# A change to a kernel

A Trainium2 kernel in raw Bass. Each change is traced through the code before it is run; then its result is given, and at the end why.

## The inputs

From the reference program:

~~~python
kernel_name = 'mk_gnn_resnorm_d1_gnn_r8_fce729'
_drawn_inputs = setup_inputs
def setup_inputs(seed: int=0):
    np.random.seed(seed)
    _w = jnp.asarray
    def _rec_inputs():
        import jax
        import jax.numpy as jnp
        _gk = jax.random.key(seed)
        x = -8.776e-05 + 1 * jax.random.normal(jax.random.fold_in(_gk, 1), (6250, 512), jnp.float32)
        _s = jax.random.randint(jax.random.fold_in(_gk, 2), (50000,), 0, 6250, jnp.int32)
        _d = jax.random.randint(jax.random.fold_in(_gk, 3), (50000,), 0, 6250, jnp.int32)
        _loop = jnp.arange(6250, dtype=jnp.int32)
        src = jnp.concatenate([_s, _d, _loop])
        dst = jnp.concatenate([_d, _s, _loop])
        _o = jnp.argsort(dst, stable=True)
        src = src[_o]
        dst = dst[_o]
        return (x, src, dst)
    x, src, dst = _rec_inputs()
    def _L0_gnn_setup():
        import jax, jax.numpy as jnp
        import numpy as np
        N_NODES = 1250
        N_EDGES = 20000
        D_IN = 512
        D_HID = 512
        D_OUT = 512
        def _gcn_norm(edge_index, n_nodes):
            loop = jnp.arange(n_nodes, dtype=edge_index.dtype)
            src = jnp.concatenate([edge_index[0], loop])
            dst = jnp.concatenate([edge_index[1], loop])
            deg = jax.ops.segment_sum(jnp.ones_like(dst, dtype=jnp.float32), dst, num_segments=n_nodes)
            dinv = jnp.where(deg > 0, jax.lax.rsqrt(jnp.maximum(deg, 1.0)), 0.0)
            norm = dinv[src] * dinv[dst]
            return (src, dst, norm)
        def _gcn_conv(x, W, b, src, dst, norm, n_nodes):
            xw = x @ W
            msg = xw[src] * norm[:, None]
            out = jax.ops.segment_sum(msg, dst, num_segments=n_nodes)
            return out + b
        key = jax.random.key(seed)
        ks = jax.random.split(key, 8)
        x = jax.random.normal(ks[0], (N_NODES, D_IN), dtype=jnp.float32)
        edge_index = jax.random.randint(ks[1], (2, N_EDGES), 0, N_NODES, dtype=jnp.int64)
        def glorot(k, fan_in, fan_out):
            s = jnp.sqrt(6.0 / (fan_in + fan_out))
            return jax.random.uniform(k, (fan_in, fan_out), dtype=jnp.float32, minval=-s, maxval=s)
        W1 = glorot(ks[2], D_IN, D_HID)
        W2 = glorot(ks[3], D_HID, D_OUT)
        W3 = glorot(ks[4], D_OUT, D_OUT)
        b1 = jnp.zeros((D_HID,), jnp.float32)
        b2 = jnp.zeros((D_OUT,), jnp.float32)
        b3 = jnp.zeros((D_OUT,), jnp.float32)
        return {'x': x, 'edge_index': edge_index, 'W1': W1, 'b1': b1, 'W2': W2, 'b2': b2, 'W3': W3, 'b3': b3}
    _L0_gnn_all = _L0_gnn_setup()
    _L0_gnn_in = {k: v for k, v in _L0_gnn_all.items() if k in ('W1', 'b1', 'W2', 'b2', 'W3', 'b3')}
    del _L0_gnn_all
    return {'x': x, 'src': src, 'dst': dst, 'L0_gnn_W1': _L0_gnn_in['W1'], 'L0_gnn_b1': _L0_gnn_in['b1'], 'L0_gnn_W2': _L0_gnn_in['W2'], 'L0_gnn_b2': _L0_gnn_in['b2'], 'L0_gnn_W3': _L0_gnn_in['W3'], 'L0_gnn_b3': _L0_gnn_in['b3']}
def setup_inputs(seed=0):
    import zlib
    import numpy as np
    out = dict(_drawn_inputs(seed))
    spreads = {'L0_gnn_b1': (0.0, 0.1), 'L0_gnn_b2': (0.0, 0.1), 'L0_gnn_b3': (0.0, 0.1)}
    factors = {}
    for name, (base, spread) in spreads.items():
        noise = np.random.default_rng([zlib.crc32(name.encode()), seed]).standard_normal(out[name].shape)
        drawn = base * np.exp(spread * noise) if base else spread * noise
        out[name] = jnp.asarray(drawn.astype(out[name].dtype))
    for name, factor in factors.items():
        out[name] = (out[name] * factor).astype(out[name].dtype)
    return out
~~~

## The kernel

This version passes the check below. Parts that the changes do not touch are left out, as marked.

~~~python
from contextlib import ExitStack
import concourse.bass as bass
from concourse import mybir
F32 = mybir.dt.float32
I32 = mybir.dt.int32
F32R = mybir.dt.float32r
BF16 = mybir.dt.bfloat16
U8 = mybir.dt.uint8
ALU = mybir.AluOpType
ACT = mybir.ActivationFunctionType
AX = mybir.AxisListType
P = 128
EPS = 1e-5
LAYERS = 3
# ... lines 15 to 19 left out
CPG = CPW * CPQ
RING_QUADS = 5
STORE_QUADS = 7
DENSE = 17
# ... lines 24 to 31 left out
BLOCK = 4
# ... lines 33 to 45 left out
def gcn_three_layers_resnorm(nc, x, src, dst, W1, b1, W2, b2, W3, b3, out):
    N, D = x.shape
# ... lines 48 to 50 left out
    LAST = N - (TILES - 1) * P
    LIST_STEPS = -(-E // (P * CPS))
# ... lines 53 to 58 left out
    TAIL_ROWS = FULL_ROWS - FULL_BLOCKS * P
    TAIL_EDGES = E - FULL_ROWS * P
    X_BATCH = 4
    LAST_WHOLE = LAST - LAST % 16
    LAST_PARTS = [(0, LAST_WHOLE), (LAST_WHOLE, LAST - LAST_WHOLE)]
# ... lines 64 to 69 stand in the diff
    CPB = GPB * LPG
    MIDS = 2 * P // LOW
    EDGES = E - N
    USED = -(-EDGES // P)
    GROUPS = -(-USED // CPG)
# ... lines 75 to 77 left out
    DENSE_GROUPS, EARLY_GROUPS = dense_groups(DENSE), dense_groups(EARLY_DENSE)
# ... lines 79 to 84 left out
    GROUP = [(layer, own) for layer in range(LAYERS) for own in range(FIRST[layer], GROUPS)]
# ... lines 86 to 88 left out
    GROUP_AT = [sum(layer < l for layer, own in GROUP) for l in range(LAYERS + 1)]
    QUAD_AT = [sum(GROUP[g][0] < l for g, a in QUAD) for l in range(LAYERS + 1)]
    QUADS_TO = [sum(h <= g for h, a in QUAD) for g in range(ALL_GROUPS)]
    LAYER_QUADS = [QUAD_AT[l + 1] - QUAD_AT[l] for l in range(LAYERS)]
    DENSE_QUADS = LAYER_QUADS[1]
    BLOCKS = (TILES - 1) // BLOCK + 1
    UNITS = BLOCKS * DENSE
    WINDOWS = DENSE * P // WINDOW
# ... lines 97 to 111 left out
    UNITS_TO = [0, DENSE_QUADS - 6, DENSE_QUADS - 24]
    LAST_TO = DENSE_QUADS - 3
    RING = STORE_QUADS * CPQ
    LOOP_TILES = TILES - 2
# ... lines 116 to 121 left out
    def unit_quads(layer):
        last = DENSE if layer == LAYERS - 1 else 0
        inner = UNITS - DENSE - last
        return ([-1] * DENSE + [UNITS_FROM + (UNITS_TO[layer] - UNITS_FROM) * k // inner for k in range(inner)]
                + [UNITS_TO[layer] + (LAST_TO - UNITS_TO[layer]) * k // DENSE for k in range(last)])
    UNIT_QUAD = [unit_quads(layer) for layer in range(LAYERS)]
    def load_quads(quads):
        at = [-1] * (BLOCK + 1)
        for b in range(2, BLOCKS):
            free = max(0, quads[(b - 1) * DENSE - 1] + 1)
            at += [free + (quads[b * DENSE] - 3 - free) * k // BLOCK for k in range(BLOCK)]
        return at
# ... lines 134 to 152 left out
    def finish_quads(layer):
        if layer > 0:
            sparse = [(first_quad(layer, LAST_GROUP[t] + 1), 0, t) for t in range(DENSE, LOOP_TILES)]
            return sorted(sparse + [(UNIT_QUAD[layer][UNITS - DENSE + t] + 1, 1, t) for t in range(DENSE)])
        ready = sorted([(first_quad(0, LAST_GROUP[t] + 1) + 2, 0, t) for t in range(EARLY_DENSE, LOOP_TILES)]
                       + [(UNIT0_QUAD[UNITS0 - EARLY_DENSE + t] + 3, 1, t) for t in range(EARLY_DENSE)])
        found, at = [], -2
        for q, late, t in ready:
            at = max(q, at + 2)
            found.append((at, late, t))
        return sorted(found)
    FINISH = [finish_quads(layer) for layer in range(LAYERS)]
    TURN_OF = [{t: k for k, (q, late, t) in enumerate(finish)} for finish in FINISH]
    def finished_at(layer, q):
        return [t for at, late, t in FINISH[layer] if at == q]
# ... lines 168 to 196 left out
    assert all(sorted(t for q, late, t in finish) == list(range(LOOP_TILES)) for finish in FINISH)
    assert all(LAST_GROUP[t] + 1 < GROUPS for t in range(LOOP_TILES)) and window_quad(WINDOWS - 1) < LAYER_QUADS[0] - 1
    assert all(q < LAYER_QUADS[layer] for layer in range(LAYERS) for q, late, t in FINISH[layer]) and EARLY[0] >= DENSE
    assert all(abs(a[0] - b[0]) > 1 for a, b in zip(FINISH[0], FINISH[0][1:])) and len(pair_of(0)) == PAIR and Y0_SLOTS == 2 * PAIR
# ... lines 201 to 205 left out
    y_dram = [nc.dram_tensor(f"y{l}_dram", [TILES * P, D], F32, kind="Internal").ap() for l in range(LAYERS)]
    with ExitStack() as ctx:
        def sb(name, shape, dt):
            return ctx.enter_context(nc.sbuf_tensor(name, shape, dt))
        def sem(name):
            return ctx.enter_context(nc.semaphore(name))
        acc = sb("acc", [P, (TILES + 1) * D], F32)
        kept = sb("kept", [P, 2, COLS], I32)
        src_idx = kept[:, 0, :]
        lo_f = kept[:, 1, :].bitcast(F32)
        idx_stage = sb("idx_stage", [P, CPS], I32)
        mask = sb("mask", [P, 2, GROUPS], F32)
        own_slot = sb("own_slot", [P, 1], F32)
        group_tile = sb("group_tile", [1, GROUPS], I32)
        mask0 = sb("mask0", [P, 2, BOUNDARY], F32)
        first_tiles = sb("first_tiles", [1, BOUNDARY], F32)
        h_sb = sb("h_sb", [P, D], F32)
        ident = sb("ident", [P, P], F32)
        ones = sb("ones", [P, P], F32)
        place_iota = sb("place_iota", [P, P], F32)
        tile_iota = sb("tile_iota", [P, TILES], F32)
        own_place = sb("own_place", [P, 1], F32)
        own_share = sb("own_share", [P, 1], F32)
        own_next = sb("own_next", [P, 1], F32)
        own_room = sb("own_room", [P, 1], F32)
        line_at = sb("line_at", [P, LINE_BLOCKS, PAIRS], F32)
        near_at = sb("near_at", [P, SHARE // NEAR], F32)
        share = sb("share", [P, 4], F32)
        line_idx = sb("line_idx", [P, LINE_BLOCKS, PAIRS], I32)
        tile_first = sb("tile_first", [P, TILES], F32)
        broken = sb("broken", [P, 13], F32)
        unordered = sb("unordered", [1, 1], I32)
# ... lines 238 to 244 stand in the diff
            row_sb = first("row_sb", [P, D], F32)
            y0_words = first("y0_words", [P, 4, D], F32)
            onehot = first("onehot", [P, STORE_QUADS, CPQ, P], F32)
            ring = first("ring", [P, RING, D], F32)
            w2_sb = first("w2_sb", [P, FB, D], F32)
            w123 = first("w123", [P, FB, D], F32)
            bias = first("bias", [P, LAYERS, D], F32)
        y_words = 2 * D
        wide0 = sb("wide0", [P, WIDE0_SLOTS, PAIR * P], F32R)
        y0_rows = sb("y0_rows", [P, 4, D], F32R)
        sb("below_dense", [P, STORE_QUADS * CPQ * P - y_words], F32)
        dense_last = sb("dense_last", [P, y_words], F32R)
        sb("ring_rows", [P, RING_QUADS * CPQ, D], F32)
        dense_first = sb("dense_first", [P, (RING - RING_QUADS * CPQ) * D], F32R)
        x_rows = sb("x_rows", [P, D], F32R)
        wide_a = sb("wide_a", [P, WIDE_SLOTS, D], F32R)
        dense_next = sb("dense_next", [P, 3 * y_words], F32R)
        above_dense = sb("above_dense", [P, D], F32R)
        assert RING - RING_QUADS * CPQ == 2 * (YSLOTS - 4) and WIDE_SLOTS == FB - 1
# ... lines 264 to 269 stand in the diff
        any_onehot = onehot[:, 0:QUADS, :, :].rearrange("p q c n -> p (q c) n")
        tmp = ring[:, 0:CPS, :].rearrange("p c d -> p (c d)")
        cut = [0]
        def carve(words):
# ... lines 274 to 296 left out
        counts_turned = h_sb[0:LIST_GROUPS, 0:2 * P]
        tile_hot = h_sb[0:LIST_GROUPS, 2 * P:2 * P + 2 * TILES].rearrange("g (k t) -> g k t", k=2)
        tile_col = h_sb[0:LIST_GROUPS, 2 * P + 2 * TILES:2 * P + 2 * TILES + 3]
# ... lines 300 to 355 left out
        y0_raw = [y0_words[:, 1, :], y0_words[:, 3, :], w2_sb[:, 2, :], w2_sb[:, 3, :]]
        a0_slots = [src_idx[:, CHUNKS:CHUNKS + PAIR * P // 4].bitcast(U8)]
        assert CHUNKS + PAIR * P // 4 <= COLS
        free_rows = y_rows[(TILES * (LAYERS - 1) - 1 - BLOCK) % YSLOTS]
        last_x = [free_rows[:, 0, :], bias[:, 2, :]]
        last_row = [row_sb, free_rows[:, 1, :]]
# ... lines 362 to 376 left out
        count_iota = row_sb[:, 0:WIDTH]
# ... lines 378 to 393 left out
        ps = ctx.enter_context(nc.psum_tensor("ps", [P, 8, 512], F32))
        ORDER_BANK, TURN_BANK, PRODUCT_BANK, DEG_BANK = 4, 4, 5, 7
        LAST_TURN_BANKS, LAST_PRODUCT_BANK = (4, 6), 2
        LIST_BANK, OWNER_BANK, HIGH_BANK = 2, 7, 0
        X_BANK, BIAS_BANK, IOTA_BANK = 4, 5, 7
# ... lines 399 to 407 left out
        x_spread = sem("x_spread")
# ... lines 409 to 466 left out
        y_ready = sem("y_ready")
        y_stored = sem("y_stored")
        y_early = sem("y_early")
        x_loaded = sem("x_loaded")
# ... lines 471 to 476 stand in the diff
        win_masks = sem("win_masks")
        win_summed = sem("win_summed")
        win_found = sem("win_found")
        win_loaded = sem("win_loaded")
# ... lines 481 to 543 left out
        def is_static(v, value):
            return isinstance(v, int) and v == value
        def node_rows(dram, t, a, rows):
            return dram[bass.ds(P * t + a, rows), :]
        def parts_of(t):
            return LAST_PARTS if is_static(t, TILES - 1) else [(0, P)]
        def parts_done(tiles):
            return 16 * (tiles + (len(LAST_PARTS) - 1 if tiles == TILES else 0))
        def tile_of(t):
            return acc[:, bass.ds(D * t, D)]
        @block.sync
        def _(sp):
# ... lines 556 to 587 left out
            for a, rows in LAST_PARTS:
# ... lines 589 to 594 left out
            def store_last_y0():
                sp.wait_ge(y0_scaled, TILES)
                sp.dma_start(node_rows(y_dram[0], TILES - 1, 0, P), acc[:, (TILES - 1) * D:TILES * D]).then_inc(y0_stored, 16)
            def store(layer, t):
                sp.wait_ge(y_ready, layer * TILES + t + 1)
                sp.dma_start(node_rows(y_dram[layer + 1], t, 0, P), acc[:, bass.ds(D * t, D)]).then_inc(y_stored, 16)
            def load_and_finish(t):
                if not is_static(t, 0):
                    sp.wait_ge(x_spread, t)
                for a, rows in parts_of(t):
                    sp.dma_start(x_sb[a:a + rows, :], node_rows(x, t, a, rows)).then_inc(x_loaded, 16)
                sp.wait_ge(o_ready, t + 1)
                for a, rows in parts_of(t):
                    sp.dma_start(node_rows(out, t, a, rows), row_sb[a:a + rows, :]).then_inc(o_stored, 16)
            def tile_work(layer, t):
                if layer < LAYERS - 1:
# ... lines 611 to 615 left out
            def load_y0(k):
# ... lines 617 to 621 left out
                sp.dma_start(y0_raw[k % Y0_SLOTS], node_rows(y_dram[0], k, 0, P)).then_inc(y0_loaded[k % Y0_SLOTS], 16)
# ... lines 623 to 656 left out
            def load_y(layer, tile):
# ... lines 658 to 660 left out
                sp.dma_start(y_rows[n % YSLOTS][:, 1, :], node_rows(y_dram[layer], source(tile), 0, P)).then_inc(y_loaded[n % YSLOTS], 16)
            def load_last_x():
                sp.wait_ge(dense_done, units_before(LAYERS - 1, BLOCKS - 1))
                sp.wait_ge(bias_spread, LAYERS - 1)
                for k in range(2):
                    t = LOOP_TILES + k
                    for a, rows in parts_of(t):
# ... lines 668 to 683 stand in the diff
                for q in range(LAYER_QUADS[0]):
                    store_a(q)
                    load_dense0(q)
                    for t in finished_at(0, q):
                        store_rows(0, t)
# ... lines 689 to 697 left out
                    sp.wait_ge(dense0_done, UNITS0)
                    load_b3()
                sp.wait_ge(y_early, 16 * BLOCK * layer)
                for k in range(1, BLOCK + 1):
                    load_y(layer, k)
# ... lines 703 to 708 stand in the diff
                for q in range(DENSE_QUADS):
                    for k in range(BLOCK + 1, TILES):
                        if LOAD_QUAD[layer][k] == q:
                            load_y(layer, k)
                    for u in range(DENSE + ASLOTS, UNITS):
                        if UNIT_QUAD[layer][u - ASLOTS] == q:
# ... lines 715 to 721 stand in the diff
                    t = LOOP_TILES + k
                    if layer < LAYERS - 1:
                        store(layer, t)
                    else:
                        sp.wait_ge(o_ready, t + 1)
                        for a, rows in parts_of(t):
                            sp.dma_start(node_rows(out, t, a, rows), last_row[k][a:a + rows, :]).then_inc(o_stored, 16)
            with order_holds(sp):
# ... lines 730 to 736 left out
                for layer in range(LAYERS):
# ... lines 738 to 746 left out
            with sp.Else():
# ... lines 748 to 754 left out
                for layer in range(LAYERS):
                    run_tiles(sp, lambda t: tile_work(layer, t))
            sp.wait_ge(o_stored, parts_done(TILES))
        @block.gpsimd
        def _(pool):
# ... lines 760 to 771 left out
            for row, by, width, base, down in rows:
                pool.iota(row, [[by, width]], base=base, channel_multiplier=down,
# ... lines 774 to 776 left out
            for row, by, width, base, down in rows:
                pool.iota(row, [[by, width]], base=base, channel_multiplier=down,
# ... lines 779 to 789 left out
            def gather(layer, s, rows, done):
                pool.indirect_dma_start(ring[:, s, :], None, y_dram[layer],
                                        bass.IndirectOffsetOnAxis(ap=rows, axis=0)).then_inc(done, 16)
# ... lines 793 to 824 left out
            def gather_any(layer, i):
                turn = pool.to_reg(layer * LIST_STEPS + 1 + i)
                rows_stored(layer)
                pool.wait_ge(any_staged, turn)
# ... lines 829 to 851 left out
        def _(pe):
# ... lines 853 to 895 left out
            at = [0]
# ... lines 897 to 987 left out
            def turn_done_tile(t):
                turn = TURN_OF[0][t]
# ... lines 990 to 994 left out
                if turn > 0:
                    pe.wait_ge(turn_copied, turn)
                    pe.wait_ge(h_ready, turn)
# ... lines 998 to 1086 left out
            def first_layer():
                for q in range(LAYER_QUADS[0]):
# ... lines 1089 to 1097 left out
                    for t in finished_at(0, q + 1):
                        turn_done_tile(t)
                    for t in finished_at(0, q):
                        multiply_tile(TURN_OF[0][t], TURN_BANK)
# ... lines 1102 to 1106 left out
            def last_tiles(layer):
# ... lines 1108 to 1112 left out
                pe.wait_ge(h_ready, LOOP_TILES)
                for j in range(2):
                    rows = tile_of(LOOP_TILES + j)
# ... lines 1116 to 1118 left out
                for j in range(2):
                    pe.wait_ge(turn_copied, LOOP_TILES + j + 1)
# ... lines 1121 to 1134 left out
            with order_holds(pe):
# ... lines 1136 to 1140 left out
                for layer in range(LAYERS):
# ... lines 1142 to 1146 left out
            with pe.Else():
                at[0] = FB
# ... lines 1149 to 1159 left out
                for layer in range(LAYERS):
# ... lines 1161 to 1166 left out
        def _(act):
            act.wait_ge(consts_ready, CONSTS)
            act.copy(iota_ps, place_iota[:, :]).then_inc(iota_spread, 1)
            act.wait_ge(edges_turned, 1)
            act.copy(dst_f, turned[:, 0:COLS]).then_inc(dst_ready, 1)
# ... lines 1172 to 1174 left out
            def copy_weights(a, b):
                for k in range(a, b):
                    act.wait_ge(w_step, k + 1)
                    act.copy(dests[k], ps[:, 5 + k % 2, :]).then_inc(w_copied, 1)
            copy_weights(0, FB)
            act.wait_ge(deg_counted, COUNTS)
            act.copy(counts.rearrange("p (b n) -> p b n", b=COUNTS),
# ... lines 1182 to 1184 left out
            act.copy(counts_turned, ps[0:LIST_GROUPS, GROUP_BANK, 256:512]).then_inc(counts_ready, 1)
            def root():
                act.wait_ge(deg_ready, 1)
                act.activation(deg[:, 1, :], deg[:, 0, :], ACT.Sqrt).then_inc(sqrt_done, 1)
            def scale_x(t):
                act.activation(tile_of(t), tile_of(t), ACT.Copy, scale=dinv[:, t:t + 1]).then_inc(y0_scaled, 1)
            def stage_rows(t):
                if not is_static(t, 0):
                    act.wait_ge(tile_turned, t)
                act.activation(row_sb[:, :], tile_of(t), ACT.Copy).then_inc(tile_staged, 1)
            def keep_turned(t):
                act.wait_ge(tile_turned, t + 1)
                if not is_static(t, 0):
                    act.wait_ge(tile_multiplied, t)
                act.activation(turned_sb, ps[:, TURN_BANK, :], ACT.Copy).then_inc(turn_copied, 1)
            def scale_rows(layer, t, h=h_sb, turn=None):
                act.wait_ge(h_ready, (layer * TILES + 1) + (t if turn is None else turn))
                act.activation(tile_of(t), h[:, :], ACT.Copy, scale=dinv[:, bass.ds(t, 1)]).then_inc(y_ready, 1)
            def spread_bias(layer):
                if layer > 0:
                    if layer == LAYERS - 1:
                        act.wait_ge(b3_loaded, 16)
                    act.copy(ps[:, BIAS_BANK, :], bias[:, layer, :]).then_inc(bias_spread, 1)
            def spread_x(t):
                act.wait_ge(x_loaded, parts_done(TILES) if is_static(t, TILES - 1) else 16 * t + 16)
                if not is_static(t, 0):
                    act.wait_ge(ln_step, LN_STEPS * t + (2 - LN_STEPS))
                act.copy(ps[:, X_BANK, :], x_sb).then_inc(x_spread, 1)
# ... lines 1213 to 1218 stand in the diff
                    stage_rows(t)
                    keep_turned(t)
                if layer < LAYERS - 1:
                    scale_rows(layer, t)
                else:
                    spread_x(t)
                    std(t)
            def copy_slots(g):
# ... lines 1227 to 1230 left out
                act.copy(slots[0:rows, g % 2, :], ps[0:rows, g % BANKS, :]).then_inc(slots_copied, 1)
            def keep_windows(windows):
                for w in windows:
# ... lines 1234 to 1237 left out
                    act.copy(a_tiles[t % 2].rearrange("p (s n) -> p s n", n=P)[:, :, WINDOW * k:WINDOW * (k + 1)],
                             ps[:, BUILD_BANK, 0:WIDTH].rearrange("p (s n) -> p s n", n=WINDOW)).then_inc(win_kept, 1)
            def high_part(layer, tile):
# ... lines 1241 to 1245 left out
                act.copy(y_parts[n % YSLOTS][:, 0, :],
                         y_rows[n % YSLOTS][:, 1, :] if tile > 0 else tile_of(source(0))).then_inc(high_ready, 1)
            def high0(k):
# ... lines 1249 to 1251 left out
                act.copy(y0_high[k % Y0_SLOTS], y0_raw[k % Y0_SLOTS]).then_inc(high0_ready, 1)
            def widen_a0(u):
# ... lines 1254 to 1257 left out
                act.copy(wide0[:, u % WIDE0_SLOTS, 0:width], a0_slots[u % A0_SLOTS][:, 0:width]).then_inc(a0_ready, 1)
            def widen_a(layer, u):
# ... lines 1260 to 1264 left out
                act.copy(wide_a[:, n % WIDE_SLOTS, 0:width], a_slots[n % ASLOTS][:, 0:width]).then_inc(a_ready, 1)
            def dense_layer(layer):
                if layer == 1:
                    for k in range(2):
                        act.wait_ge(a_stored[k], 16 * ((DENSE + 1 - k) // 2))
                    act.wait_ge(tile_multiplied, TILES)
                high_part(layer, 0)
                for u in units_at(layer, -1):
# ... lines 1273 to 1292 stand in the diff
                    windows = windows_at(q)
                    for k in splits0_at(q):
                        high0(k)
                    keep_windows(windows[:1])
                    if q + 1 == QUADS_TO[g]:
                        copy_slots(g)
                    for t in finished_at(0, q + 1):
                        keep_turned(TURN_OF[0][t])
# ... lines 1301 to 1303 left out
                    for t in finished_at(0, q):
                        scale_rows(0, t, h_sb, TURN_OF[0][t])
            def last_tiles(layer):
                if layer == 0:
                    act.wait_ge(dense0_done, UNITS0)
                    for k in range(2):
                        act.wait_ge(tile_turned, LOOP_TILES + k + 1)
                        act.activation(last_turned[k], ps[:, LAST_TURN_BANKS[k], :], ACT.Copy).then_inc(turn_copied, 1)
                for k in range(2):
# ... lines 1313 to 1319 stand in the diff
                act.wait_ge(x_all_loaded, 16 * (1 + len(LAST_PARTS)))
                for k in range(X_BATCHES):
                    for r in range(X_BATCH):
                        scale_x(X_BATCH * k + r)
# ... lines 1324 to 1326 left out
                for layer in range(LAYERS):
# ... lines 1328 to 1333 left out
            with act.Else():
# ... lines 1335 to 1337 left out
                act.wait_ge(x_all_loaded, 16 * (1 + len(LAST_PARTS)))
                for t in range(TILES):
                    scale_x(t)
                for layer in range(LAYERS):
# ... lines 1342 to 1344 left out
        def _(dve):
# ... lines 1346 to 1360 left out
            mark(dve.tensor_tensor(share[:, 1:2], own_share[:, :], near_dst[:, 0:1], ALU.subtract))
            mark(dve.tensor_tensor(share[:, 2:3], own_next[:, :], near_dst[:, SHARE:SHARE + 1], ALU.subtract))
            link(dve.tensor_tensor(share[:, 3:4], own_room[:, :], near_dst[:, 0:1], ALU.add))
            link(dve.tensor_scalar(owner, line_from, share[:, 1:2], None, ALU.is_ge))
            dve.scalar_tensor_tensor(out=owner, in0=line_from, scalar=share[:, 2:3], in1=owner,
                                     op0=ALU.is_lt, op1=ALU.mult).then_inc(owner_ready, 1)
# ... lines 1367 to 1379 left out
            link(dve.tensor_scalar(group_first, group_place.bitcast(I32), float(P), None, ALU.mult))
            link(dve.tensor_tensor(rel.rearrange("p (g c) -> p g c", c=LPG), used.rearrange("p (g c) -> p g c", c=LPG),
                                   group_first.unsqueeze(2).broadcast_to([P, LIST_GROUPS, LPG]), ALU.subtract))
# ... lines 1383 to 1394 left out
            def pack_ids():
                dve.wait_ge(line_found, 1)
                mark(dve.tensor_tensor(line_idx[:, :, :].rearrange("p b h -> p (b h)"),
                                       ps[:, OWNER_BANK, P // 2:P // 2 + LINE_BLOCKS * PAIRS],
                                       line_at[:, :, :].rearrange("p b h -> p (b h)"), ALU.add))
                mark(dve.scalar_tensor_tensor(out=packed, in0=here, scalar=SRC_BITS, in1=near_src,
                                              op0=ALU.logical_shift_left, op1=ALU.bitwise_or))
                mark(dve.tensor_scalar(sign, here, share[:, 0:1], None, ALU.subtract))
            def pack_moves():
# ... lines 1404 to 1406 left out
                mark(dve.tensor_tensor(ends, after, here, ALU.subtract))
            def drop_ends():
                caught_up()
                link(dve.tensor_scalar(moving, ends, -1.0, None, ALU.add))
                mark(dve.tensor_tensor(packed, packed, moving, ALU.bitwise_and))
            def check_loops():
                mark(dve.tensor_tensor(near_src, near_src, here, ALU.not_equal))
                caught_up()
                link(dve.scalar_tensor_tensor(out=near_src, in0=near_src, scalar=-1.0, in1=ends, op0=ALU.add, op1=ALU.add))
            def check_ends():
                link(dve.tensor_tensor(near_src, near_src, ends, ALU.mult))
                mark(dve.tensor_reduce(broken[:, 0:1], near_src, AX.X, ALU.max))
            def check_spread():
                spread = lists[:, 0:LIST_CHUNKS - SPAN]
                link(dve.tensor_tensor(spread, used[:, SPAN:LIST_CHUNKS], used[:, 0:LIST_CHUNKS - SPAN], ALU.subtract))
# ... lines 1422 to 1424 left out
                mark(dve.tensor_tensor(narrow[:, 0:at_line], near_dst[:, PAIR_REACH:LINE], near_dst[:, 0:at_line], ALU.subtract))
                link(dve.tensor_tensor(narrow[:, at_line:SHARE], far_dst, near_dst[:, at_line:SHARE], ALU.subtract))
                link(dve.tensor_reduce(broken[:, 10:11], narrow, AX.X, ALU.max))
                far = lists[:, 0:DENSE_CHUNKS + 2 * CPS]
                link(dve.tensor_tensor(far, used[:, 2:DENSE_CHUNKS + 2 * CPS + 2], used[:, 0:DENSE_CHUNKS + 2 * CPS], ALU.subtract))
# ... lines 1430 to 1478 left out
            link(dve.tensor_scalar(tile_col[:, 2:3], tile_col[:, 1:2], 1.0, None, ALU.add))
# ... lines 1480 to 1492 left out
            def keep_lines():
# ... lines 1494 to 1505 left out
                at = HIGH_BANK * 512 + EARLY_GROUPS * CPG
                dve.tensor_copy(first_tiles[:, :], turned[0:1, at:at + (BOUNDARY - 1) * CPG + 1:CPG]).then_inc(first_ready, 1)
                link(dve.tensor_copy(group_tile[:, :], turned[0:1, HIGH_BANK * 512:HIGH_BANK * 512 + CHUNKS:CPG]))
            def keep_groups():
# ... lines 1510 to 1512 left out
                mark(dve.tensor_tensor(line_vals.rearrange("p (w c) -> p w c", c=CPW), lo_f[:, 0:CHUNKS].rearrange("p (w c) -> p w c", c=CPW),
                                       firsts.unsqueeze(2).broadcast_to([P, CHUNKS // CPW, CPW]), ALU.subtract))
                dve.wait_ge(slots_ready, 1)
                mark(dve.tensor_scalar(slot_i, ps[:, IOTA_BANK, SLOT_AT:SLOT_AT + GROUPS], own_slot[:, 0:1], None, ALU.add))
                mark(dve.tensor_scalar(mask[:, 0, :], lows, own_place[:, 0:1], 0.5, ALU.is_le, ALU.mult))
# ... lines 1518 to 1523 left out
                dve.tensor_scalar(mask[:, 1, :], lows, own_place[:, 0:1], 0.5, ALU.is_gt, ALU.mult).then_inc(groups_ready, 1)
# ... lines 1525 to 1527 left out
                for part in range(2):
                    dve.scalar_tensor_tensor(out=mask0[:, part, :], in0=ps[:, GROUP_BANK, FIRST_AT:FIRST_AT + BOUNDARY],
                                             scalar=float(EARLY_DENSE - part), in1=mask[:, part, EARLY_GROUPS:EARLY_GROUPS + BOUNDARY],
                                             op0=ALU.is_ge, op1=ALU.mult).then_inc(mask0_ready, 1)
                dve.wait_ge(mask0_ready, 2)
            def invert_degrees(twice):
                d, root, t1 = deg[:, 0, :], deg[:, 1, :], deg[:, 2, :]
                dve.tensor_scalar(d, ps[:, DEG_BANK, 0:TILES], 1.0, None, ALU.add).then_inc(deg_ready, 1)
                dve.wait_ge(sqrt_done, 1)
                link(dve.reciprocal(root, root))
                link(dve.tensor_tensor(t1, root, root, ALU.mult))
                link(dve.tensor_tensor(t1, t1, d, ALU.mult))
                link(dve.tensor_scalar(t1, t1, -0.5, 1.5, ALU.mult, ALU.add))
                link(dve.tensor_tensor(dinv[:, :], root, t1, ALU.mult))
                dve.tensor_scalar(dinv_sum[:, :], dinv[:, :], twice, None, ALU.mult).then_inc(dinv_ready, 1)
# ... lines 1543 to 1564 left out
            def add_group(g, units=0):
# ... lines 1566 to 1574 left out
                for part in range(2):
                    rows = tile_of(t + part)
                    near = mask0[:, part, g:g + 1] if g < BOUNDARY else mask[:, part, own:own + 1]
                    dve.scalar_tensor_tensor(out=rows, in0=ps[:, PLACE_BANK, :], scalar=near,
                                             in1=rows, op0=ALU.mult, op1=ALU.add).then_inc(added, 1)
            def bias_rows(layer, t, h=h_sb, bank=PRODUCT_BANK, turn=None):
                k = t if turn is None else turn
                if layer == 0:
                    dve.wait_ge(tile_multiplied, k + 1)
                if h is h_sb and not (layer == 0 and is_static(k, 0)):
                    dve.wait_ge(y_ready, layer * TILES + k)
# ... lines 1586 to 1605 stand in the diff
                dve.wait_ge(w_loaded, 16 * 4)
                dve.wait_ge(ln_step, stats_done)
# ... lines 1608 to 1619 stand in the diff
                else:
                    norm_rows(t)
            def tiles_ready(layer):
                if layer == 0:
                    dve.wait_ge(y0_scaled, TILES)
# ... lines 1625 to 1627 left out
            def window_masks():
# ... lines 1629 to 1634 left out
                for b in range(WIN_BLOCKS):
                    if b > 0:
                        mark(dve.tensor_scalar(own_tile[:, b:b + 1], own_tile[:, 0:1], float(P // WPT * b), None, ALU.add))
                    mark(dve.tensor_scalar(own_node[:, b:b + 1], own_place[:, :], float(WINDOW), float(WINDOW * P * b), ALU.mult, ALU.add))
                dve.tensor_scalar(before_win, before_win, own_place[:, 0:1], None, ALU.is_gt).then_inc(win_masks, 1)
                caught_up()
            def find_windows():
                dve.wait_ge(win_summed, 1)
                for b in range(WIN_BLOCKS):
                    mark(dve.scalar_tensor_tensor(out=win_sums[:, 0:DENSE], in0=tile_iota[:, 0:DENSE], scalar=own_tile[:, b:b + 1],
                                                  in1=ps[:, BUILD_BANK, 0:DENSE], op0=ALU.is_equal, op1=ALU.mult))
                    mark(dve.scalar_tensor_tensor(out=win_sums[:, DENSE:2 * DENSE], in0=tile_iota[:, 0:DENSE], scalar=own_tile[:, b:b + 1],
                                                  in1=ps[:, BUILD_BANK, P:P + DENSE], op0=ALU.is_lt, op1=ALU.mult))
                    caught_up()
                    link(dve.tensor_reduce(win_first[:, b:b + 1], win_sums, AX.X, ALU.add))
                link(dve.tensor_tensor(win_first, win_first, own_node, ALU.subtract))
                mark(dve.tensor_scalar(win_limit, win_first, -1.0, float(DENSE_EDGES - HALF), ALU.mult, ALU.add))
                dve.tensor_copy(win_idx, win_first).then_inc(win_found, 1)
                caught_up()
            def value_windows():
# ... lines 1655 to 1663 left out
                link(dve.tensor_tensor(held, count_iota[:, 0:WIN_EDGES].unsqueeze(1).broadcast_to(wide), dst_win[:, :, 0:WIN_EDGES], ALU.subtract))
                for b in range(WIN_BLOCKS):
                    mark(dve.scalar_tensor_tensor(out=keep_win[:, b, :], in0=held[:, b, :], scalar=win_limit[:, b:b + 1],
                                                  in1=keep_win[:, b, :], op0=ALU.is_lt, op1=ALU.mult))
                caught_up()
                for b in range(WIN_BLOCKS):
                    mark(dve.tensor_scalar(held[:, b, :], dst_win[:, b, 0:WIN_EDGES], own_node[:, b:b + 1], None, ALU.subtract))
                caught_up()
                mark(dve.scalar_tensor_tensor(out=keep_win, in0=held, scalar=float(WINDOW), in1=keep_win, op0=ALU.is_lt, op1=ALU.mult))
                link(dve.scalar_tensor_tensor(out=v_win, in0=v_win, scalar=1.0, in1=held, op0=ALU.add, op1=ALU.add))
                caught_up()
                dve.tensor_tensor(v_win, v_win, keep_win, ALU.mult).then_inc(win_values, 1)
            def keep_columns(k):
                dve.wait_ge(win_turned, k + 1)
                columns = (v_cols, lo_cols)[k]
                for h in range(2):
                    dve.tensor_scalar(columns[:, h * WINDOWS:(h + 1) * WINDOWS], ps[:, TURN_BANKS[h], 0:WINDOWS],
                                      (-float(HALF + 1), 0.0)[k], None, ALU.add).then_inc(win_columns, 1)
                dve.wait_ge(win_columns, 2 * (k + 1))
            def stage_window(w):
                if w >= 2:
                    dve.wait_ge(win_built, w - 1)
                for h in range(2):
                    at = h * WINDOWS + w
                    dve.tensor_scalar(lo_hot[:, w % 2, h, :], v_iota[:, HALF:HALF + P], lo_cols[:, at:at + 1], None, ALU.is_equal)
                    one = dve.tensor_scalar(v_hot[:, w % 2, h, :], v_iota, v_cols[:, at:at + 1], None, ALU.is_equal)
# ... lines 1690 to 1701 left out
            def low_part(layer, tile):
                n = TILES * (layer - 1) + tile
                dve.wait_ge(high_ready, n + 1)
                dve.tensor_tensor(y_parts[n % YSLOTS][:, 1, :], y_rows[n % YSLOTS][:, 1, :] if tile > 0 else tile_of(source(0)),
                                  y_parts[n % YSLOTS][:, 0, :].bitcast(F32), ALU.subtract).then_inc(split_ready, 1)
            def low0(k):
                dve.wait_ge(high0_ready, k + 1)
                dve.tensor_tensor(y0_low[k % Y0_SLOTS], y0_raw[k % Y0_SLOTS], y0_high[k % Y0_SLOTS].bitcast(F32),
                                  ALU.subtract).then_inc(split0_ready, 1)
            def add0_unit(u, groups):
# ... lines 1712 to 1716 left out
                rows = tile_of(u % EARLY_DENSE)
                dve.scalar_tensor_tensor(out=rows, in0=ps[:, DENSE_BANKS[u % 2], :], scalar=0.5, in1=rows,
                                         op0=ALU.mult, op1=ALU.add).then_inc(dense0_added, 1)
            def add_unit(layer, u, groups):
# ... lines 1721 to 1725 left out
                rows = tile_of(u % DENSE)
                dve.scalar_tensor_tensor(out=rows, in0=ps[:, DENSE_BANKS[n % 2], :], scalar=0.5, in1=rows,
                                         op0=ALU.mult, op1=ALU.add).then_inc(dense_added, 1)
            def dense_layer(layer):
# ... lines 1730 to 1734 left out
                for q in range(DENSE_QUADS):
                    n = QUAD_AT[layer] + q
                    g, a = QUAD[n]
                    if q > 0:
                        for u in units_at(layer, q - 1):
                            add_unit(layer, u, max(GROUP_AT[layer], g - (1 if a == 0 else 0)))
                            units += 1
# ... lines 1742 to 1748 stand in the diff
                            dve.wait_ge(added, 2 * g)
# ... lines 1750 to 1758 stand in the diff
                    for u in units0_at(q - 1):
                        add0_unit(u, g - (1 if a == 0 else 0))
                    finish_quad(q)
                    if a == 0 and q > 0:
                        add_group(g - 1)
                    build(q)
                    for t in finished_at(0, q):
                        bias_rows(0, t, h_sb, TURN_BANK, TURN_OF[0][t])
                    for k in splits0_at(q):
                        low0(k)
            def last_tiles(layer):
                add_group(GROUP_AT[layer + 1] - 1, units_before(layer, BLOCKS) if layer > 0 else 0)
                dve.wait_ge(added, 2 * GROUP_AT[layer + 1])
                for k in range(2):
                    t = LOOP_TILES + k
# ... lines 1774 to 1780 stand in the diff
                n = TILES * i + t
                before = layer * LIST_STEPS * TILES
                dve.tensor_scalar(dst_off, dst_keep[:, bass.ds(CPS * i, CPS)], tile_first[:, bass.ds(t, 1)], None,
                                  ALU.subtract).then_inc(any_off, 1)
# ... lines 1785 to 1790 left out
                dve.tensor_tensor(tile_of(t), tile_of(t), ps[:, 0, :], ALU.add).then_inc(any_added, 1)
            linked = count[0]
            with order_holds(dve):
# ... lines 1794 to 1807 left out
                for layer in range(LAYERS):
# ... lines 1809 to 1814 left out
            with dve.Else():
# ... lines 1816 to 1833 left out
                for layer in range(LAYERS):
# ... lines 1835 to 1856 left out
~~~

## The check

Each version is built for the chip and then run in the instruction-level simulator with its race detector on. The run must end, and the outputs must be finite and agree with the reference within bounds. A version can fail by a data race, a semaphore race, a deadlock, NaN or inf, wrong values, a read of memory that it has not written, or a refusal by the build. The simulator fills memory that was never written with NaN and refuses most reads of bytes that still belong to an earlier tile. The race detector takes semaphore waits and drains, with what follows from them, as order. Queue order serves between TensorE's matmuls and transposes, except in the row-tile case below; on another engine it does not order a compute instruction's write after an earlier compute instruction's read, whatever the distance. It also counts as data races, when nothing orders them, two engines on one PSUM bank and 32-partition quadrant, reads included; two matmuls from different row tiles of one tiling mode into one bank and quadrant; and two Pool instructions in which different Q7 cores both read or both write the same 16 partitions, the cores being counted from each operand's start partition. A wait on an engine's compute instruction covers its earlier compute instructions. Most reads of SBUF or PSUM bytes last written under another tensor's name are refused, padding included.

## Change 1, to the kernel above

~~~diff
--- before.py
+++ after.py
@@ -64,6 +64,7 @@
     NEAR_PARTS = [(0, P - 16), (P - 16, 15)]
     X_BATCHES = (TILES - 1) // X_BATCH
     LN_STEPS = 6
+    NORM_STEPS = 5
     W_STEPS = 4 * FB + 4
     W_EARLY = 3 * FB + 2
     GPB = LIST_GROUPS // COUNTS
@@ -238,7 +239,7 @@
         dinv = sb("dinv", [P, TILES], F32)
         dinv_sum = sb("dinv_sum", [P, TILES], F32)
         deg = sb("deg", [P, 3, TILES], F32)
-        ln = sb("ln", [P, 12], F32)
+        ln = sb("ln", [P, 24], F32)
         with ExitStack() as shared:
             def first(name, shape, dt):
                 return shared.enter_context(nc.sbuf_tensor(name, shape, dt))
@@ -264,6 +265,7 @@
         wT, w23, w1_sb = (ring[:, CPS + k * FB:CPS + (k + 1) * FB, :] for k in range(3))
         w3_sb = w123
         x_sb = w2_sb[:, 0, :]
+        x_bufs = [x_sb, y0_words[:, 2, :]]
         turned_sb = w2_sb[:, 1, :]
         last_turned = [w2_sb[:, 2 + k, :] for k in range(2)]
         last_h = [h_sb, row_sb]
@@ -471,6 +473,9 @@
         last_x_loaded = sem("last_x_loaded")
         ln_step = sem("ln_step")
         std_ready = sem("std_ready")
+        norm_step = sem("norm_step")
+        root_ready = sem("root_ready")
+        scale_step = sem("scale_step")
         o_ready = sem("o_ready")
         o_stored = sem("o_stored")
         win_consts = sem("win_consts")
@@ -668,16 +673,16 @@
                         sp.dma_start(last_x[k][a:a + rows, :], node_rows(x, t, a, rows)).then_inc(last_x_loaded, 16)
             def load_x(k):
                 if k < LOOP_TILES:
-                    if k > 0:
-                        sp.wait_ge(x_spread, k)
-                    sp.dma_start(x_sb[:, :], node_rows(x, FINISH[LAYERS - 1][k][2], 0, P)).then_inc(x_loaded, 16)
+                    if k > 1:
+                        sp.wait_ge(x_spread, k - 1)
+                    sp.dma_start(x_bufs[k % 2], node_rows(x, FINISH[LAYERS - 1][k][2], 0, P)).then_inc(x_loaded, 16)
             def store_rows(layer, t):
                 k = TURN_OF[layer][t]
                 if layer < LAYERS - 1:
                     sp.wait_ge(y_ready, layer * TILES + k + 1)
                     sp.dma_start(node_rows(y_dram[layer + 1], t, 0, P), tile_of(t)).then_inc(y_early if t in EARLY else y_stored, 16)
                 else:
-                    load_x(k + 1)
+                    load_x(k + 2)
                     sp.wait_ge(o_ready, k + 1)
                     sp.dma_start(node_rows(out, t, 0, P), row_sb[:, :]).then_inc(o_stored, 16)
             def first_layer():
@@ -703,6 +708,7 @@
             def dense_layer(layer):
                 if layer == LAYERS - 1:
                     load_x(0)
+                    load_x(1)
                 for u in range(ASLOTS, DENSE + ASLOTS):
                     load_a(layer, u)
                 sp.wait_ge(y_stored, 16 * (TILES - BLOCK) * layer)
@@ -715,7 +721,10 @@
                             load_a(layer, u)
                     if layer == LAYERS - 1 and UNIT_QUAD[layer][UNITS - DENSE] + 1 == q:
                         load_last_x()
-                    for t in finished_at(layer, q):
+                    for t in finished_at(layer, q - (1 if layer == LAYERS - 1 else 0)):
+                        store_rows(layer, t)
+                if layer == LAYERS - 1:
+                    for t in finished_at(layer, DENSE_QUADS - 1):
                         store_rows(layer, t)
             def last_tiles(layer):
                 for k in range(2):
@@ -1213,6 +1222,15 @@
             def std(t):
                 act.wait_ge(ln_step, LN_STEPS * t + 5)
                 act.activation(ln[:, 9:10], ln[:, 8:9], ACT.Sqrt).then_inc(std_ready, 1)
+            def spread_turn(k):
+                act.wait_ge(x_loaded, 16 * k + 16)
+                if k > 0:
+                    act.wait_ge(norm_step, NORM_STEPS * (k - 1) + 2)
+                act.copy(ps[:, X_BANK, :], x_bufs[k % 2]).then_inc(x_spread, 1)
+            def root_turn(k):
+                at = 12 * (k % 2)
+                act.wait_ge(norm_step, NORM_STEPS * (k + 1))
+                act.activation(ln[:, at + 9:at + 10], ln[:, at + 8:at + 9], ACT.Sqrt).then_inc(root_ready, 1)
             def any_work(layer, t):
                 if layer == 0:
                     act.wait_ge(any_added, any_done(0))
@@ -1273,20 +1291,27 @@
                     widen_a(layer, u)
                 for q in range(DENSE_QUADS):
                     g = QUAD[QUAD_AT[layer] + q][0]
+                    if layer == LAYERS - 1:
+                        for t in finished_at(layer, q - 1)[-1:]:
+                            root_turn(TURN_OF[layer][t])
                     for tile in splits_at(layer, q):
                         high_part(layer, tile)
                     if QUAD_AT[layer] + q + 1 == QUADS_TO[g]:
                         copy_slots(g)
                     if layer == LAYERS - 1:
-                        for t in finished_at(layer, q):
-                            spread_x(TURN_OF[layer][t])
+                        done = finished_at(layer, q)
+                        for t in done:
+                            spread_turn(TURN_OF[layer][t])
+                            if t != done[-1]:
+                                root_turn(TURN_OF[layer][t])
                     for u in units_at(layer, q + 1):
                         widen_a(layer, u)
-                    for t in finished_at(layer, q):
-                        if layer == LAYERS - 1:
-                            std(TURN_OF[layer][t])
-                        else:
+                    if layer < LAYERS - 1:
+                        for t in finished_at(layer, q):
                             scale_rows(layer, t, h_sb, TURN_OF[layer][t])
+                if layer == LAYERS - 1:
+                    for t in finished_at(layer, DENSE_QUADS - 1)[-1:]:
+                        root_turn(TURN_OF[layer][t])
             def first_layer():
                 for q in range(LAYER_QUADS[0]):
                     g = QUAD[q][0]
@@ -1313,7 +1338,7 @@
                     if layer < LAYERS - 1:
                         scale_rows(layer, LOOP_TILES + k, last_h[k])
                     else:
-                        std(LOOP_TILES + k)
+                        root_turn(LOOP_TILES + k)
             with order_holds(act):
                 root()
                 act.wait_ge(dinv_ready, 1)
@@ -1586,20 +1611,16 @@
                 dve.scalar_tensor_tensor(out=h[:, :], in0=ps[:, bank, :] if layer == 0 else tile_of(t),
                                          scalar=dinv_sum[:, bass.ds(t, 1)], in1=bias[:, 0, :] if layer == 0 else ps[:, BIAS_BANK, :],
                                          op0=ALU.mult, op1=ALU.add).then_inc(h_ready, 1)
-            def norm_rows(t, last=None, turn=None):
+            def norm_rows(t):
                 row = h_sb[:, :]
-                k = t if turn is None else turn
-                done = LN_STEPS * k
-                if not is_static(k, 0):
-                    dve.wait_ge(o_ready, k)
+                done = LN_STEPS * t
+                if not is_static(t, 0):
+                    dve.wait_ge(o_ready, t)
                 dve.scalar_tensor_tensor(out=row, in0=tile_of(t), scalar=dinv_sum[:, bass.ds(t, 1)], in1=ps[:, BIAS_BANK, :],
                                          op0=ALU.mult, op1=ALU.add).then_inc(ln_step, 1)
-                if last is None:
-                    dve.wait_ge(x_spread, k + 1)
-                elif last == 0:
-                    dve.wait_ge(last_x_loaded, 16 * (1 + len(LAST_PARTS)))
+                dve.wait_ge(x_spread, t + 1)
                 dve.wait_ge(ln_step, done + 1)
-                dve.tensor_tensor(row, row, ps[:, X_BANK, :] if last is None else last_x[last], ALU.add).then_inc(ln_step, 1)
+                dve.tensor_tensor(row, row, ps[:, X_BANK, :], ALU.add).then_inc(ln_step, 1)
                 dve.wait_ge(ln_step, done + 2)
                 dve.bn_stats(ln[:, 0:6], row).then_inc(ln_step, 1)
                 stats_done = dve.to_reg(done + 3)
@@ -1608,12 +1629,40 @@
                 dve.bn_aggr(ln[:, 6:8], ln[:, 0:6]).then_inc(ln_step, 1)
                 dve.wait_ge(ln_step, done + 4)
                 dve.tensor_scalar(ln[:, 8:9], ln[:, 7:8], EPS, None, ALU.add).then_inc(ln_step, 1)
-                dve.wait_ge(std_ready, k + 1)
+                dve.wait_ge(std_ready, t + 1)
                 dve.reciprocal(ln[:, 10:11], ln[:, 9:10]).then_inc(ln_step, 1)
                 dve.wait_ge(ln_step, done + 6)
-                if last != 1 and not is_static(k, 0):
+                if not is_static(t, 0):
+                    dve.wait_ge(o_stored, 16 * t)
+                dve.tensor_scalar(row_sb[:, :], row, ln[:, 6:7], ln[:, 10:11], ALU.subtract, ALU.mult).then_inc(o_ready, 1)
+            norm_h = [h_sb[:, :], y0_words[:, 0, :]]
+            def begin_norm(k, t, last=None):
+                h, at, done = norm_h[k % 2], 12 * (k % 2), NORM_STEPS * k
+                if k > 1:
+                    dve.wait_ge(o_ready, k - 1)
+                dve.scalar_tensor_tensor(out=h, in0=tile_of(t), scalar=dinv_sum[:, t:t + 1], in1=ps[:, BIAS_BANK, :],
+                                         op0=ALU.mult, op1=ALU.add).then_inc(norm_step, 1)
+                if last is None:
+                    dve.wait_ge(x_spread, k + 1)
+                elif last == 0:
+                    dve.wait_ge(last_x_loaded, 16 * (1 + len(LAST_PARTS)))
+                dve.wait_ge(norm_step, done + 1)
+                dve.tensor_tensor(h, h, ps[:, X_BANK, :] if last is None else last_x[last], ALU.add).then_inc(norm_step, 1)
+                dve.wait_ge(norm_step, done + 2)
+                dve.bn_stats(ln[:, at:at + 6], h).then_inc(norm_step, 1)
+                dve.wait_ge(norm_step, done + 3)
+                dve.bn_aggr(ln[:, at + 6:at + 8], ln[:, at:at + 6]).then_inc(norm_step, 1)
+                dve.wait_ge(norm_step, done + 4)
+                dve.tensor_scalar(ln[:, at + 8:at + 9], ln[:, at + 7:at + 8], EPS, None, ALU.add).then_inc(norm_step, 1)
+            def finish_norm(k, last=None):
+                h, at = norm_h[k % 2], 12 * (k % 2)
+                dve.wait_ge(root_ready, k + 1)
+                dve.reciprocal(ln[:, at + 10:at + 11], ln[:, at + 9:at + 10]).then_inc(scale_step, 1)
+                dve.wait_ge(scale_step, k + 1)
+                if last != 1 and k > 0:
                     dve.wait_ge(o_stored, 16 * k)
-                dve.tensor_scalar(row_sb[:, :] if last is None else last_row[last][:, :], row, ln[:, 6:7], ln[:, 10:11], ALU.subtract, ALU.mult).then_inc(o_ready, 1)
+                dve.tensor_scalar(row_sb[:, :] if last is None else last_row[last][:, :], h, ln[:, at + 6:at + 7], ln[:, at + 10:at + 11],
+                                  ALU.subtract, ALU.mult).then_inc(o_ready, 1)
             def rows(layer, t):
                 if layer < LAYERS - 1:
                     bias_rows(layer, t)
@@ -1742,7 +1791,11 @@
                     finish_quad(n)
                     if a == 0 and q > 0:
                         add_group(g - 1, units_before(layer, 0) + units)
-                    for t in finished_at(layer, q):
+                    if layer == LAYERS - 1:
+                        for t in finished_at(layer, q - 1)[-1:]:
+                            finish_norm(TURN_OF[layer][t])
+                    done = finished_at(layer, q)
+                    for t in done:
                         if t < DENSE:
                             dve.wait_ge(dense_added, units_before(layer, 0) + units)
                         else:
@@ -1750,9 +1803,14 @@
                         if layer < LAYERS - 1:
                             bias_rows(layer, t, turn=TURN_OF[layer][t])
                         else:
-                            norm_rows(t, turn=TURN_OF[layer][t])
+                            begin_norm(TURN_OF[layer][t], t)
+                            if t != done[-1]:
+                                finish_norm(TURN_OF[layer][t])
                     for tile in splits_at(layer, q):
                         low_part(layer, tile)
+                if layer == LAYERS - 1:
+                    for t in finished_at(layer, DENSE_QUADS - 1)[-1:]:
+                        finish_norm(TURN_OF[layer][t])
             def first_layer():
                 for q in range(LAYER_QUADS[0]):
                     g, a = QUAD[q]
@@ -1774,7 +1832,10 @@
                     if layer < LAYERS - 1:
                         bias_rows(layer, t, last_h[k], LAST_PRODUCT_BANK + k)
                     else:
-                        norm_rows(t, k)
+                        begin_norm(t, t, k)
+                if layer == LAYERS - 1:
+                    for k in range(2):
+                        finish_norm(LOOP_TILES + k, k)
             def stage_any(i):
                 dve.tensor_copy(idx_stage[:, :], src_idx[:, bass.ds(CPS * i, CPS)]).then_inc(any_staged, 1)
             def add_any(layer, i, t):
~~~

### Trace

1. Hunks, in order.
- `NORM_STEPS = 5` is a new constant.
- `ln` grows from 12 to 24 words (48 bytes more per partition), giving two halves of 12.
- `x_bufs = [x_sb, y0_words[:, 2, :]]`: two landing buffers for rows of x.
- New semaphores `norm_step`, `root_ready`, `scale_step`. `x_loaded`, `x_spread`, `o_ready` and `o_stored` stay single.
- `load_x(k)` waits for `x_spread >= k - 1` only from k = 2. `store_rows` prefetches `load_x(k + 2)`.
- `dense_layer` on sync issues `load_x(0)` and `load_x(1)`; last-layer stores move one quad later, with a tail loop.
- ACT: `spread_turn` and `root_turn` replace `spread_x` and `std` in the ordered path; the root of a quad's last tile moves one quad later.
- DVE: `norm_rows` is kept for the other path; `begin_norm` and `finish_norm` use `norm_h = [h_sb, y0_words[:, 0, :]]`.
- Last tiles: two begins, then two finishes; ACT does two `root_turn`.

2. Sizes first. N = 6250 gives 49 tiles, LAST = 106, `LOOP_TILES` = 47. The turns k run 0 to 46 in the dense loop, and 47 and 48 are the last tiles. The growth in `ln` is small.

3. Are the new bytes in `y0_words` owned by another name when read? `y0_rows` is reallocated over the freed `first` tensors, and layer 0 uses it for split rows. In the last layer x arrives by DMA into `y0_words[:, 2, :]` and ACT reads it as `x_bufs[1]`, under the same name. `y0_words[:, 0, :]` is written by the first `scalar_tensor_tensor` of `begin_norm` before any read. Both last writers carry the reader's name.

4. Can layer 0's reads of those bytes still be running? `sp.wait_ge(dense0_done, UNITS0)` stands ahead of `load_b3()` in the code before the `y_early` wait. The branch around it is not printed, but the last layer's x loads also depend on rows of earlier layers through the sync program. On DVE, the layer-0 unit additions precede the norm by two layers. No conflict shows in the printed lines.

5. Buffer reuse: k = 2 writes `x_bufs[0]` after `x_spread >= 1`, which is the increment of `spread_turn(0)`, reader of that buffer. k = 3 writes `x_bufs[1]` after `x_spread >= 2`. At k = 46, the wait is 45, the copy of turn 44. The write after read is closed by `sp.wait_ge(x_spread, k - 1)`.

6. Now the arrival side. Sync runs `load_x(0)` then `load_x(1)` with no wait between them, since `if k > 1:` skips both. Each ends `.then_inc(x_loaded, 16)` on the one semaphore. ACT runs `act.wait_ge(x_loaded, 16 * k + 16)`, which for k = 0 is 16. Can increments of the second transfer meet that wait?

7. The Trainium skill, page "DMA: Bandwidth & Descriptors", states that a DMA's 16 counts come from engines that finish independently, and that two DMAs in flight sharing one semaphore let a wait for the first be met by the second's early counts. Here 10 counts of x row-block 0 and 6 of row-block 1 make 16. Unless something else orders them, `act.copy(ps[:, X_BANK, :], x_bufs[0])` may then read partitions that have not landed.

8. Does anything else order them? One queue issues both, yet the same page says completion is not FIFO per issuing engine and a shared queue does not order two DMAs. Later waits of sync, such as `y_stored` and those in `load_a`, come after both issues. ACT waits on nothing between the two loads, for none separates them. The wait likely remains ambiguous.

9. Did the earlier version have the same shape? It issued `load_x(k + 1)` only after `sp.wait_ge(x_spread, k)` with its old k, so after the copy that itself waited for the preceding full count; one load was in flight at a time. The other streams agree: `y0_loaded[k % Y0_SLOTS]` and `y_loaded[n % YSLOTS]` have a semaphore per slot, and `last_x_loaded` and `x_all_loaded` are awaited only at their totals.

10. A middle trip: turn k = 10. `store_rows` of turn 10 issues `load_x(12)` after `x_spread >= 11`, so row-blocks 0 to 10 have landed, provided the counts mean that; that wait does not cover load 11. If nothing else covers load 11, loads 11 and 12 are then together on `x_loaded`, and `spread_turn(11)` waits for 192, which counts of load 12 can help to fill. The shape repeats through the layer; at turn 46, `load_x(48)` is skipped by `k < LOOP_TILES`.

11. `o_stored` for comparison: `finish_norm(k)` waits `16 * k` before writing `row_sb`, and store k needs `o_ready >= k + 1`. So store k follows the full arrival of store k - 1, and one is in flight. The two last stores overlap, but only the final total `parts_done(TILES)` is awaited after them. This count is sound.

12. DVE and ACT steps. `begin_norm(k)` raises `norm_step` by 5, and `root_turn(k)` waits `5 * (k + 1)`. `spread_turn(k)` overwrites bank 4 after `5 * (k - 1) + 2`, the second operation of the previous turn, which read that bank. The `ln` halves and `norm_h` halves are reused at k after `o_ready >= k - 1`, which is the finish of k - 2. For k = 48 that wait is 47, met by finish 46 in the dense loop. `scale_step` orders the reciprocal ahead of its use.

13. Order of turns: for a last tile of quad q, DVE does begin at q and finish at q + 1; ACT does spread at q and root at q + 1; sync stores at q + 1. For two tiles in a quad, the first does spread, begin, root, finish in line. No cycle appears in these lines; some waits in `load_a` are left out, so a stall cannot be excluded fully.

14. Ranking. Certain on every schedule is that loads 0 and 1 share `x_loaded` with the wait for 16 between their totals. Data read too early follows from the same cause, but the wait itself is what is ambiguous and is met first. The forecast is a semaphore race on `x_loaded` at `spread_turn(0)`.

Verdict before the run: it fails with a semaphore race (chance of passing: 6 in 100).

### Result

The version failed with a semaphore race.

~~~text
SemaphoreRace: Activation (I-22917) waits for semaphore $172 x_loaded >= 432, which can be met by SP (I-1889) (incremented it to 432) and also by SP (I-1893) (incremented it to 448): on hardware the wait may pass after either.
~~~

## Trying a fix

Steps 6 to 10 found this fault. The message shows it at turn 26: Activation waits for 16 * 26 + 16 = 432, while SP's loads 26 and 27 raise x_loaded to 432 and 448. Each x_bufs slot needs its own arrival count.

~~~diff
--- before.py
+++ after.py
@@ -477,4 +477,5 @@
         root_ready = sem("root_ready")
         scale_step = sem("scale_step")
+        x_arrived = [x_loaded, sem("x_odd_loaded")]
         o_ready = sem("o_ready")
         o_stored = sem("o_stored")
@@ -676,5 +677,5 @@
                     if k > 1:
                         sp.wait_ge(x_spread, k - 1)
-                    sp.dma_start(x_bufs[k % 2], node_rows(x, FINISH[LAYERS - 1][k][2], 0, P)).then_inc(x_loaded, 16)
+                    sp.dma_start(x_bufs[k % 2], node_rows(x, FINISH[LAYERS - 1][k][2], 0, P)).then_inc(x_arrived[k % 2], 16)
             def store_rows(layer, t):
                 k = TURN_OF[layer][t]
@@ -1224,5 +1225,5 @@
                 act.activation(ln[:, 9:10], ln[:, 8:9], ACT.Sqrt).then_inc(std_ready, 1)
             def spread_turn(k):
-                act.wait_ge(x_loaded, 16 * k + 16)
+                act.wait_ge(x_arrived[k % 2], 16 * (k // 2) + 16)
                 if k > 0:
                     act.wait_ge(norm_step, NORM_STEPS * (k - 1) + 2)
~~~

Load k follows x_spread >= k - 1, raised by spread_turn(k - 2) after its full arrival wait, so each semaphore has one load in flight. Turn 26 now waits for 224 on the even one. The other path still counts on x_loaded alone. One semaphore more is a small cost. The remaining risk is a fault hidden until now, such as the reuse of y0_words after layer 0 or a stall from the later stores. Chance of passing: 80 in 100.

The patched version passed the check.

The pass confirms that a semaphore per buffer removes the reported race, and that the reuse of `y0_words` and the later stores cause no failure in the simulator; the patched version was not run on a chip. The patch cures the fault: a wait for one load can no longer be filled by the next. It keeps two loads in flight and gives up none of the change, at the price of one semaphore.

## Why change 1 failed

The deciding rule is on the Trainium skill's DMA page: a DMA's 16 counts come from engines that finish independently, so with two DMAs in flight on one semaphore a wait for the first can be met by counts of the second. A chip could be harmed: counts of the later load can fill the 16 while some of the earlier one is stale, and `act.copy` reads it (not run). Before the change, `sp.wait_ge(x_spread, k)` kept one load in flight.

The trace in hindsight. The verdict was right. Step 7 decided it by the shared-semaphore rule, and step 9 explained why the older version was safe. Step 14's forecast is not borne out in "at `spread_turn(0)`": the report is of a later turn, of the shape that step 10 gives. Why turns 0 to 25 drew no report is not shown. Steps 4 and 13 leaned on left-out lines; the patched version's pass shows that those places cause no failure in the simulator. Step 11's reading of `o_stored` also agrees with that pass.

To carry over. When a DMA prefetch is deepened from one transfer in flight to two, check that a wait for one transfer cannot be filled by the next one's increments. One sound way is a semaphore for each buffer, with that buffer's next load ordered after the consumer's wait.
